# A change to a kernel

A Trainium2 kernel in raw Bass. Each change is traced through the code before it is run; then its result is given, and at the end why.

## The kernel

This version passes the check below. Parts that the changes do not touch are left out, as marked.

~~~python
import math
import concourse.bass as bass
from concourse import mybir
from contextlib import ExitStack
class Chain:
    def __init__(self, engine, done):
        self.engine, self.done, self.base, self.n, self.per, self.turn = engine, done, 0, 0, 0, 0
    def enter(self, turn, per):
        if not self.per:
            self.base += self.n
        self.turn, self.per, self.n = turn, per, 0
    def leave(self, turns):
        assert self.n == self.per, (self.n, self.per)
        self.base, self.per, self.turn, self.n = self.base + turns * self.per, 0, 0, 0
    def __call__(self, instruction):
        instruction.then_inc(self.done, 1)
        self.n += 1
        self.engine.wait_ge(self.done, self.turn * self.per + (self.base + self.n))
def await_turn(engine, sem, turn, per, value):
    if isinstance(turn, int):
        if per * turn + value > 0:
            engine.wait_ge(sem, per * turn + value)
    else:
        engine.wait_ge(sem, turn * per + value)
def gnn_moe_kernel(nc, x, src, dst, edge_weight, gnn_w, gate_w, gate_b, w1, b1, w2, b2, gamma, beta, out):
    fp32, bf16, i32, u32, i16 = mybir.dt.float32, mybir.dt.bfloat16, mybir.dt.int32, mybir.dt.uint32, mybir.dt.int16
    ALU, ACT, AX = mybir.AluOpType, mybir.ActivationFunctionType, mybir.AxisListType
    ds = bass.ds
    P = 128
    N, D = x.shape
    NE = src.shape[0]
    EX, _, F = w1.shape
    EPS = 1e-5
    NB = D // P
    NW = -(-N // P)
# ... lines 36 to 38 left out
    NP = NW * P
# ... lines 40 to 44 left out
    assert P * COLS >= NE > (P - 1) * COLS
    RESTE = NE - (P - 1) * COLS
    RG = 16
    SP_ = 32
    KR = SP_ // RG
    KG = 2 * KR
    QC = P * KG
    assert 2 * P * SP_ >= P * CT + NW * (RG - 1)
    PIECES = 3
# ... lines 54 to 63 stand in the diff
    FB = F // P
    MAXT = 2 * NP // P + EX
    NWT = MAXT // 2 + 1
    CAP = NP + P
    RW = 264
    TOKEN, CHOICE = D, D + 1
    slots_dram = nc.dram_tensor("slots", [EX * CAP, RW], fp32).ap()
    y_dram = nc.dram_tensor("expert_out", [2 * NP + 5 * P, D], fp32).ap()
    xn_dram = nc.dram_tensor("xn_rows", [NP, D], fp32).ap()
    recs_dram = nc.dram_tensor("edge_groups", [GROWS + NC * QC, 2 * RG], fp32).ap()
    ctx = ExitStack()
    with ctx:
        def sb(name, shape, dt):
            return ctx.enter_context(nc.sbuf_tensor(name, shape, dt))
        def bank(name, shape, dt=fp32):
            return ctx.enter_context(nc.psum_tensor(name, shape, dt))
        def sem(name):
            return ctx.enter_context(nc.semaphore(name))
# ... lines 82 to 89 stand in the diff
        upper = sb("upper", [P, P], bf16)
        ones_b = sb("ones_b", [P, P], bf16)
        nil = sb("nil", [P, D], bf16)
        x1 = sb("x1", [P, NWT, D], fp32)
        rstd2 = sb("rstd2", [P, NWT], fp32)
        shift2 = sb("shift2", [P, NWT], fp32)
# ... lines 96 to 98 left out
        gate_sb = sb("gate_sb", [P, NB, EX], fp32)
        gate_bb = sb("gate_bb", [P, EX], fp32)
        b1_cols = sb("b1_cols", [P, EX * FB], fp32)
        gathering = ctx.enter_context(ExitStack())
        def sb(name, shape, dt):
            return gathering.enter_context(nc.sbuf_tensor(name, shape, dt))
# ... lines 105 to 112 stand in the diff
            return prepare.enter_context(nc.sbuf_tensor(name, shape, dt))
        b1_rows = sb("b1_rows", [EX * FB, P], fp32)
        w_rows = sb("w_rows", [P, NB, D], fp32)
        src_i = sb("src_i", [P, COLS], i32)
        dst_e = sb("dst_e", [P, COLS], i32)
        wgt_e = sb("wgt_e", [P, COLS], fp32)
        win_i = sb("win_i", [P, COLS], i32)
        low_i = sb("low_i", [P, COLS], i32)
# ... lines 121 to 124 left out
        assert 3 * (TT + GR) * 4 >= VALUES * COLS * 2
        pieces = tables[:].rearrange("p q e -> p (q e)")[:, 0:VALUES * COLS // 2].bitcast(bf16).rearrange("p (e v b) -> p e v b", v=VALUES, b=2)
# ... lines 127 to 138 left out
        wmask = sb("wmask", [P, NW, NC], fp32)
        gw = sb("gw", [P, NW, NC], fp32)
        iota_wi = gw[:].bitcast(i32)
        padded = iota_wi.rearrange("p w c -> p (w c)")
        gsum = sb("gsum", [P, NW], fp32)
        wsum = sb("wsum", [P, NW], fp32)
# ... lines 145 to 151 stand in the diff
        dest_i = sb("dest_i", [P, KG, NC], i32)
        slot_i, row_n = (there[:].rearrange("p (t c) -> p t c", t=CT) for there in (win_i, src_i))
        RP, RJ, RM = 3, 2, 3
        place_at = 0
        def again(*shape):
            nonlocal place_at
# ... lines 158 to 171 left out
        recs = again(NC * KG, 2 * RG).rearrange("p (c k) (f s) -> p c k f s", c=NC, f=2)
        rec_rows = again(TBLK, P // RG, 2 * RG).rearrange("p b g (f s) -> p b g f s", f=2)
# ... lines 174 to 176 left out
        code_i = again(1, TT).bitcast(i32).rearrange("p a t -> p (a t)")
# ... lines 178 to 184 left out
        xn = [sb("xn", [P, WB, D], fp32), x1[:, NW:NW + WB, :]]
        zeros = x1[:, NW + WB:NWT, :]
        ZW = GROWS // P * 2 * RG // 4
        assert ZW <= (NWT - NW - WB) * D
        bk = [bank(f"bank{i}", [P, 512]) for i in range(8)]
        sums_at = [[bk[4 + q], bk[2 + q]] for q in range(2)]
# ... lines 191 to 200 left out
        dve_own = sem("dve_own")
        dve_steps = sem("dve_steps")
        act_steps = sem("act_steps")
        pe_steps = sem("pe_steps")
        pool_steps = sem("pool_steps")
        sp_steps = sem("sp_steps")
# ... lines 207 to 240 left out
        with nc.Block() as block:
            @block.sync
            def _(sp):
                def edges(to, given, there):
                    sp.dma_start(to[0:112, :], given[0:112 * COLS].rearrange("(p e) -> p e", e=COLS)).then_inc(there, 16)
                    sp.dma_start(to[112:P - 1, :], given[112 * COLS:(P - 1) * COLS].rearrange("(p e) -> p e", e=COLS)).then_inc(there, 16)
                    sp.dma_start(to[P - 1:P, 0:RESTE], given[(P - 1) * COLS:NE].rearrange("(p e) -> p e", p=1)).then_inc(there, 16)
# ... lines 248 to 251 left out
                for t in range(WT - 1):
                    sp.dma_start(x1[:, t * WB:(t + 1) * WB, :],
# ... lines 254 to 258 left out
                sp.dma_start(x1[0:LASTW, NW - 1, :], x[(NW - 1) * P:N, :]).then_inc(x_in[WT - 1], 16)
# ... lines 260 to 281 left out
            def _(pool):
# ... lines 283 to 300 left out
                pool.memset(x1[:, NW - 1, :], 0.0).then_inc(pads_set, 1)
# ... lines 302 to 316 left out
            def _(act):
# ... lines 318 to 339 left out
                for k, (numbers, unit) in enumerate(((low_i, 1.0), (code, 256.0), (dst_e, 65536.0))):
                    act.wait_ge(code_ready, k + 1)
                    act.activation(pieces[:, :, 2 * k, :], by_two(numbers), ACT.Copy, scale=unit).then_inc(pieces_set, 1)
                act.wait_ge(wgt_in, 48)
                act.activation(pieces[:, :, 1, :], by_two(wgt_e), ACT.Copy).then_inc(pieces_set, 1)
                act.wait_ge(left_ready, 1)
                act.activation(pieces[:, :, 3, :], by_two(wgt_e), ACT.Copy).then_inc(pieces_set, 1)
                deviations(0)
                deviations(1)
                for t in range(WT):
                    if t == 3:
                        act.wait_ge(placed, 1)
                        for h, rows in enumerate((iota_f, iota_next)):
                            act.activation(iota_rows[:, h * P:(h + 1) * P, :], rows[:, :, None].to_broadcast([P, P, 2]), ACT.Copy).then_inc(rows_set, 1)
# ... lines 354 to 356 left out
                act.wait_ge(w_t, NB)
                for b in range(NB):
                    act.activation(wT[:, b, :], bk[6][:, b * D:(b + 1) * D], ACT.Copy).then_inc(wT_ready, 1)
                act.wait_ge(b1_turned, 1)
                act.activation(b1_cols[:], bk[7][:, 0:EX * FB], ACT.Copy).then_inc(b1_taken, 1)
                act.wait_ge(rec_rows_in, 16 * TBLK)
                for b in range(TBLK):
                    m = min(P, TT - b * P)
                    act.activation(by_field[0:m, b, :, :].rearrange("p f (g s) -> p f g s", s=RG),
                                   rec_rows[0:m, b, :, :, :].rearrange("p g f s -> p f g s"), ACT.Copy).then_inc(fields_parted, 1)
            @block.vector
            def _(dve):
                link = Chain(dve, dve_own)
                v = nc.vector
                def factors(t):
# ... lines 372 to 374 left out
                    v.tensor_tensor(shift[:, these], minus_mean[:, these], rstd[:, these], ALU.mult).then_inc(shift_ready, 1)
                def mark(a):
                    c0, c1 = PARTS[a]
                    n = c1 - c0
                    for t0 in range(0, CT, 14):
                        v.tensor_tensor(hot[a][:, t0:t0 + 14, :, :],
                                        win_b[:, t0:t0 + 14, None, c0:c1].to_broadcast([P, 14, NW, n]),
                                        iota_w[:, None, :, 0:n].to_broadcast([P, 14, NW, n]), ALU.is_equal).then_inc(hot_ready[a], 1)
                def starts(a):
                    c0, c1 = PARTS[a]
                    n = c1 - c0
                    before, totals = (bk[2 * a + i][:, 0:NW * n] for i in range(2))
                    pad = padded[:, 0:NW * n]
                    dve.wait_ge(totals_ready[a], 2)
                    link(v.tensor_scalar(pad, totals, float(RG - 1), None, ALU.add))
                    link(v.tensor_scalar(pad, pad, RG.bit_length() - 1, None, ALU.arith_shift_right))
                    link(v.tensor_copy(groups[:, c0:c1, :], pad.rearrange("p (w c) -> p c w", c=n)))
                    link(v.tensor_tensor_scan(gend[:, c0:c1, :].rearrange("p c w -> p (c w)"), cmask[:, c0:c1, :].rearrange("p c w -> p (c w)"),
                                              groups[:, c0:c1, :].rearrange("p c w -> p (c w)"), 0.0, ALU.mult, ALU.add))
                    v.tensor_copy(gstart[:, c0:c1, NW], gend[:, c0:c1, NW - 1])
                    link(v.tensor_tensor(gstart[:, c0:c1, 0:NW], gend[:, c0:c1, :], groups[:, c0:c1, :], ALU.subtract))
                    link(v.scalar_tensor_tensor(cum[a][:, 2 * CB - 1, :, :], gstart[:, c0:c1, 0:NW].rearrange("p c w -> p w c"), float(RG),
                                                before.rearrange("p (w c) -> p w c", c=n), ALU.mult, ALU.add))
                added = numbers = 0
                def place(a):
                    nonlocal added, numbers
# ... lines 401 to 403 left out
                    for t in range(CT):
                        if t > 0:
                            dve.wait_ge(cum_added, added + t)
# ... lines 407 to 409 left out
                        if t % CB == CB - 1:
                            dve.wait_ge(cum_added, added + t + 1)
                            these, at = slice(t + 1 - CB, t + 1), (t + 1 - CB) % (2 * CB)
                            v.tensor_tensor(h16[:, these, :, :].rearrange("p t w c -> p (t w c)"), hot[a][:, these, :, :].rearrange("p t w c -> p (t w c)"),
                                            cum[a][:, at:at + CB, :, :].rearrange("p t w c -> p (t w c)"), ALU.mult).then_inc(numbered, 1)
                    added += CT
# ... lines 416 to 424 left out
                    link(v.tensor_scalar(row, slot, SP_.bit_length() - 1, None, ALU.arith_shift_right))
# ... lines 426 to 428 left out
                def destinations():
                    for c in range(NC):
                        v.memset(delta[:, c, NW:NW + 1], float(JUNK + c * QC))
                    link(v.tensor_copy(gw[:], groups[:].rearrange("p c w -> p w c")))
                    link(v.tensor_reduce(gsum[:], gw[:], AX.X, ALU.add))
                    link(v.tensor_scalar(wsum[:], gsum[:], float(LEAST), None, ALU.max))
                    link(v.tensor_tensor_scan(wend[:], ones[:, 0:NW], wsum[:], 0.0, ALU.mult, ALU.add))
                    link(v.tensor_tensor(wstart[:], wend[:], wsum[:], ALU.subtract))
                    link(v.tensor_tensor_scan(gpos.rearrange("p w c -> p (w c)"), wmask[:].rearrange("p w c -> p (w c)"),
                                              gw[:].rearrange("p w c -> p (w c)"), 0.0, ALU.mult, ALU.add))
                    link(v.tensor_tensor(gpos, gpos, gw[:], ALU.subtract))
                    link(v.tensor_tensor(gpos, gpos, wstart[:, :, None].to_broadcast([P, NW, NC]), ALU.add))
                    link(v.tensor_tensor(delta[:, :, 0:NW], gpos.rearrange("p w c -> p c w"), gstart[:, :, 0:NW], ALU.subtract))
                    v.tensor_copy(step[:, :, 0:1], delta[:, :, 0:1])
                    link(v.tensor_tensor(step[:, :, 1:NW + 1], delta[:, :, 1:NW + 1], delta[:, :, 0:NW], ALU.subtract))
                    for k in range(KG):
                        s = v.scalar_tensor_tensor(passed[:, k, :, :].rearrange("p c w -> p (c w)"), gstart[:].rearrange("p c w -> p (c w)"),
                                                   q_f[:, k:k + 1], step.rearrange("p c w -> p (c w)"), ALU.is_le, ALU.mult)
                    link(s)
                    link(v.tensor_reduce(dest_f[:], passed, AX.X, ALU.add))
# ... lines 449 to 463 stand in the diff
                    if n >= RP:
                        dve.wait_ge(permuted, n - RP + 1)
                    v.tensor_tensor(rowhot[n % RP], iota_rows[:, None, :, :].to_broadcast([P, HB, 2 * P, 2]),
                                    row_b[:, c, ts].rearrange("p (h b) -> p h b", b=2)[:, :, None, :].to_broadcast([P, HB, 2 * P, 2]), ALU.is_equal).then_inc(rowhot_ready, 1)
                    if n >= RJ:
                        dve.wait_ge(fields_ready, n - RJ + 1)
                    v.tensor_tensor(colhot[n % RJ], iota_rows[:, None, 0:SP_, :].to_broadcast([P, HB, SP_, 2]),
                                    place_b[:, c, ts].rearrange("p (h b) -> p h b", b=2)[:, :, None, :].to_broadcast([P, HB, SP_, 2]), ALU.is_equal).then_inc(colhot_ready, 1)
                def fill(n):
# ... lines 473 to 477 left out
                    v.tensor_tensor(fields[n % RM], colhot[n % RJ][:, :, None, :, :].to_broadcast([P, HB, VALUES, SP_, 2]),
                                    pieces[:, pairs, :, None, :].to_broadcast([P, HB, VALUES, SP_, 2]),
                                    ALU.mult).then_inc(fields_ready, 1)
# ... lines 481 to 488 left out
                v.tensor_copy(iota_f[:], iota_i[:])
                v.tensor_scalar(iota_next[:], iota_i[:], float(P), None, ALU.add)
# ... lines 491 to 498 left out
                v.tensor_scalar(win_i[:], src_i[:], SH, None, ALU.arith_shift_right)
# ... lines 500 to 506 left out
                v.tensor_scalar(dst_e[:], dst_e[:], 8, None, ALU.arith_shift_right).then_inc(code_ready, 1)
                mark(1)
                dve.wait_ge(pieces_set, 4)
                v.tensor_tensor(by_two(wgt_e), by_two(wgt_e), pieces[:, :, 1, :], ALU.subtract).then_inc(left_ready, 1)
                starts(0)
                place(0)
# ... lines 513 to 515 left out
                place(1)
# ... lines 517 to 522 left out
                link(v.tensor_tensor(pieces[:, :, 5, :], by_two(wgt_e), pieces[:, :, 3, :], ALU.subtract))
# ... lines 524 to 534 left out
                v.memset(row_f[:, TT:TT + GR], 0.0)
                v.memset(wgt_f[:, TT:TT + GR], 0.0)
                v.memset(dst_i[:, TT:TT + GR], 0)
                for b in range(TBLK):
                    m = min(P, TT - b * P)
                    dve.wait_ge(recs_turned, b + 1)
                    here = slice(b * P, b * P + m)
                    v.tensor_copy(wgt_f[:, here], bk[b % 4][:, P:P + m])
                    link(v.tensor_copy(code_i[:, here], bk[b % 4][:, 0:m]))
                    dve.sem_inc(tables_ready, 1)
                    v.tensor_scalar(dst_i[:, here], code_i[:, here], SH + 1, None, ALU.arith_shift_right)
                    link(v.tensor_scalar(code_i[:, here], code_i[:, here], TWO - 1, None, ALU.bitwise_and))
                    v.tensor_copy(row_f[:, here], code_i[:, here])
            @block.tensor
            def _(pe):
                pe.wait_ge(consts, 9)
                def count(a):
                    c0, c1 = PARTS[a]
                    n = NW * (c1 - c0)
                    for t0 in range(0, CT, 14):
                        pe.wait_ge(hot_ready[a], t0 // 14 + 1)
                        for i, by in enumerate((upper, ones_b)):
                            for t in range(t0, t0 + 14):
                                s = nc.tensor.matmul(bk[2 * a + i][:, 0:n], by[:], hot[a][:, t, :, :].rearrange("p w c -> p (w c)"),
# ... lines 559 to 564 left out
                for b in range(NB):
                    for a in range(NB):
                        s = nc.tensor.transpose(bk[6][:, b * D + a * P:b * D + (a + 1) * P], w_rows[:, a, b * P:(b + 1) * P], ident[:])
                    s.then_inc(w_t, 1)
                pe.wait_ge(b1_in, 16)
                nc.tensor.transpose(bk[7][:, 0:EX * FB], b1_rows[:], ident[0:EX * FB, 0:EX * FB]).then_inc(b1_turned, 1)
# ... lines 571 to 582 left out
                for b in range(TBLK):
                    m = min(P, TT - b * P)
                    pe.wait_ge(fields_parted, b + 1)
                    if b >= 4:
                        pe.wait_ge(tables_ready, b - 3)
                    for f in range(2):
                        s = nc.tensor.transpose(bk[b % 4][:, f * P:f * P + m], by_field[0:m, b, f, :], ident[0:m, 0:m])
                    s.then_inc(recs_turned, 1)
# ... lines 591 to 614 stand in the diff
                window(w, w % 2)
            with engine.Fori(2, NW // 2) as i:
# ... lines 617 to 707 stand in the diff
                    for b in range(NB):
                        s = nc.tensor.transpose(bk[2 + q][:, b * P:(b + 1) * P], agg[q][:, b * P:(b + 1) * P], ident[:])
                    s.then_inc(agg_turned, 1)
# ... lines 711 to 737 stand in the diff
                project(NW - 1, 0)
            @block.scalar
            def _(act):
                def turned(w, q):
# ... lines 742 to 747 stand in the diff
                    act.sem_inc(act_steps, 1)
# ... lines 749 to 756 stand in the diff
            with engine.Fori(0, (WT - 3) // 2) as i:
                body(i * 2 + 1, 1, 2)
                body(i * 2 + 2, 0, 2)
            body(WT - 2, 1, 1)
            body(WT - 1, 0, 0)
        def sb(name, shape, dt):
            return ctx.enter_context(nc.sbuf_tensor(name, shape, dt))
# ... lines 764 to 769 left out
        counts_i = sb("counts_i", [1, EX], i32)
        ntiles_i = sb("ntiles_i", [1, EX], i32)
        ntiles_f = sb("ntiles_f", [1, EX], fp32)
        ends_f = sb("ends_f", [1, EX], fp32)
        tiles_i = sb("expert_tiles_i", [1, EX + 1], i32)
        w1_sb = sb("w1_sb", [P, 2, NB, F], fp32)
# ... lines 776 to 782 left out
        def load_w1(engine, e, q):
            engine.dma_start(w1_sb[:, q, :, :], w1[ds(e, 1), :, :].rearrange("e (b p) f -> p (e b) f", p=P)).then_inc(w1_in[q], 16)
        def load_w2(engine, e, q):
            engine.dma_start(w2_sb[:, q, :, :], w2[ds(e, 1), :, :].rearrange("e (b p) d -> p (e b) d", p=P)).then_inc(w2_in[q], 16)
        gate_stage = ctx.enter_context(ExitStack())
        def sb(name, shape, dt):
            return gate_stage.enter_context(nc.sbuf_tensor(name, shape, dt))
# ... lines 790 to 797 left out
        xgT = sb("xgT", [P, 2, 2, NB, P], fp32)
# ... lines 799 to 807 left out
        slot_i = sb("slot_i", [P, 2, K2], i32)
# ... lines 809 to 830 left out
        def fill(engine, q):
            engine.wait_ge(counts_ready, 1)
            with engine.Fori(0, EX // 2) as i:
                e = i * 2 + q
                count = engine.value_load(counts_i[0:1, ds(e, 1)], min_val=0, max_val=NP)
                engine.dma_start(slots_dram[ds(e * CAP + count, P), :], filler[:, q, :]).then_inc(filled[q], 16)
        with nc.Block() as block:
# ... lines 838 to 849 left out
            def _(pool):
                def body(t, q, more):
                    pool.wait_ge(slots_ready, t + 1)
                    pool.wait_ge(xr_ready, t + 1)
                    pool.sem_inc(pool_steps, 1)
                    for n in range(K2):
                        pool.indirect_dma_start(slots_dram, bass.IndirectOffsetOnAxis(ap=slot_i[:, q, n:n + 1], axis=0),
                                                xr[q][:, n // 2, :], None).then_inc(sent[q], 16)
# ... lines 858 to 861 left out
            def _(act):
# ... lines 863 to 869 left out
                def rows(t, q):
                    await_turn(act, sent[q], t, 8 * K2, -8 * K2 * q)
# ... lines 872 to 875 left out
                def body(t, q, more):
                    act.wait_ge(norm2_ready, t + 1)
                    await_turn(act, xg_turned, t, NPAIR, 0)
                    act.sem_inc(act_steps, 1)
                    for j in range(WB):
                        norm(xg[:, j, :], t, j).then_inc(xg_ready, 1)
                    for g, windows in enumerate(PAIRED):
                        n = len(windows)
                        act.wait_ge(xg_turned, t * NPAIR + (g + 1))
                        await_turn(act, gated, t, NPAIR, g - 1)
                        act.activation(xgT[:, g % 2, 0:n, :, :], bk[g % 2][:, 0:n * D].rearrange("p (w b n) -> p w b n", w=n, b=NB),
                                       ACT.Copy).then_inc(xgT_ready, 1)
                    if more > 0:
                        deviations(t + 1)
                    rows(t, q)
# ... lines 891 to 897 left out
            def _(pe):
                def turn_windows(t, g):
                    pe.wait_ge(xg_ready, t * WB + (PAIRED[g][-1] + 1))
                    await_turn(pe, xgT_ready, t, NPAIR, g - 1)
# ... lines 902 to 906 left out
                def body(t, q, more):
                    await_turn(pe, logits_taken, t, 1, 0)
                    turn_windows(t, 0)
                    for g, windows in enumerate(PAIRED):
                        if g + 1 < NPAIR:
                            turn_windows(t, g + 1)
                        pe.wait_ge(xgT_ready, t * NPAIR + (g + 1))
                        for w, j in enumerate(windows):
                            for b in range(NB):
                                s = nc.tensor.matmul(bk[2][:, j * EX:(j + 1) * EX], xgT[:, g % 2, w, b, :], gate_sb[:, b, :],
                                                     start=b == 0, stop=b == NB - 1)
                        s.then_inc(gated, 1)
                    pe.wait_ge(hot_ready, t + 1)
                    nc.tensor.matmul(bk[3][:, 0:K2 * EX], upper[:], hot[:].rearrange("p n e -> p (n e)"),
                                     start=True, stop=False, skip_group_check=True)
                    for n in range(1, K2):
                        nc.tensor.matmul(bk[3][:, n * EX:K2 * EX], ones_b[:], hot[:, 0:K2 - n, :].rearrange("p n e -> p (n e)"),
                                         start=False, stop=False, skip_group_check=True)
                    nc.tensor.matmul(bk[3][:, 0:K2 * EX].rearrange("p (n e) -> p n e", e=EX), ones_b[:],
                                     carry[:, None, :].to_broadcast([P, K2, EX]),
                                     start=False, stop=True, skip_group_check=True).then_inc(ranked, 1)
                window_turns(pe, body)
                pe.wait_ge(counted, 1)
                nc.tensor.matmul(bk[0][0:1, 0:EX], ones_b[:, 0:1], carry[:], start=True, stop=True).then_inc(counted, 1)
            @block.vector
            def _(dve):
                link = Chain(dve, gate_own)
                v = nc.vector
                def measure(t):
# ... lines 936 to 938 left out
                    dve.sem_inc(dve_steps, 1)
# ... lines 940 to 948 left out
                def body(t, q, more):
# ... lines 950 to 963 left out
                    dve.sem_inc(dve_steps, 1)
# ... lines 965 to 984 left out
                    await_turn(dve, sent[q], t, 8 * K2, -8 * K2 * q)
# ... lines 986 to 1017 left out
                v.tensor_tensor(gap[:], top2[:, :, 1], top2[:, :, 0], ALU.subtract).then_inc(gap_ready, 1)
# ... lines 1019 to 1025 left out
        def sb(name, shape, dt):
            return expert_stage.enter_context(nc.sbuf_tensor(name, shape, dt))
# ... lines 1028 to 1062 left out
        with nc.Block() as block:
            @block.sync
            def _(sp):
                def tile(i, e, q, s, lo):
                    sp.wait_ge(xt_turned, s + 1)
                    sp.wait_ge(xt_read, s + 1)
                    sp.dma_start(xt[:], slots_dram[ds((e * CAP + (s - lo) * P).with_bounds(min_val=0, max_val=EX * CAP - P), P), :]).then_inc(xt_in, 16)
# ... lines 1070 to 1075 left out
                sp.sem_inc(sp_steps, 1)
# ... lines 1077 to 1084 left out
                def tile(i, e, q, s, lo):
                    pool.wait_ge(y_ready, s + 2)
                    pool.sem_inc(pool_steps, 1)
                    with pool.If((s & 1) == 0):
                        pool.indirect_dma_start(y_dram, bass.IndirectOffsetOnAxis(ap=to_i[:, 0, :], axis=0),
                                                y_sb[:, 0, :], None).then_inc(y_sent[0], 16)
                    with pool.Else():
                        pool.indirect_dma_start(y_dram, bass.IndirectOffsetOnAxis(ap=to_i[:, 1, :], axis=0),
                                                y_sb[:, 1, :], None).then_inc(y_sent[1], 16)
                    pool.nop()
# ... lines 1095 to 1099 left out
            def _(act):
                act.sem_inc(hT_ready, 1)
                def tile(i, e, q, s, lo):
                    act.wait_ge(down_done, s + 1)
                    for f in range(FB):
                        act.wait_ge(up_done, s * FB + (f + 1))
                        act.activation(hT[:, f, :], bk[f][:, 0:P], ACT.Relu,
                                       bias=b1_cols[:, ds(e * FB + f, 1)]).then_inc(hT_ready, 1)
                    act.activation(half_of(xn2, s), half_of(x1, s), ACT.Identity,
                                   bias=shift2[:, ds(s >> 1, 1)], scale=rstd2[:, ds(s >> 1, 1)]).then_inc(xn2_ready, 1)
                def end(i, e, q, hi):
# ... lines 1111 to 1120 left out
            def _(pe):
# ... lines 1122 to 1129 left out
                def start(i, e, q):
                    pe.wait_ge(w1_in[q], i * 16 + 16)
                    pe.sem_inc(pe_steps, 1)
                def tile(i, e, q, s, lo):
                    pe.wait_ge(xtT_ready, s + 1)
                    pe.wait_ge(hT_ready, s * FB + 1)
                    for f in range(FB):
                        for b in range(NB):
                            m = nc.tensor.matmul(bk[f][:, 0:P], w1_sb[:, q, b, f * P:(f + 1) * P], xtT[:, b, :],
                                                 start=b == 0, stop=b == NB - 1)
                        m.then_inc(up_done, 1)
                    pe.wait_ge(xt_in, s * 16 + 32)
                    turn_tile()
                    pe.wait_ge(y_ready, s + 1)
                    pe.wait_ge(w2_in[q], i * 16 + 16)
                    for f in range(FB):
                        pe.wait_ge(hT_ready, s * FB + (f + 2))
                        m = nc.tensor.matmul(bk[5][:, 0:D], hT[:, f, :], w2_sb[:, q, f, :], start=f == 0, stop=f == FB - 1)
                    m.then_inc(down_done, 1)
                experts(pe, start, tile, nothing)
            @block.vector
            def _(dve):
                link = Chain(dve, expert_own)
                v = nc.vector
                def take_tile():
                    v.tensor_copy(held[:], xt[:, TOKEN:CHOICE + 1]).then_inc(xt_read, 1)
                    v.tensor_copy(xtT[:], bk[4][:, 0:D].rearrange("p (b n) -> p b n", b=NB)).then_inc(xtT_ready, 1)
# ... lines 1157 to 1164 left out
                def tile(i, e, q, s, lo):
                    dve.wait_ge(xt_read, s + 2)
                    v.tensor_scalar(other[:], held[:, 1:2], iota_f[:, ds(e, 1)], float(NP), ALU.not_equal, ALU.mult).then_inc(expert_own, 1)
                    dve.wait_ge(expert_own, s * 2 + 2)
                    dve.wait_ge(y_sent[0], (s >> 1) * 16 + 16)
                    dve.wait_ge(y_sent[1], ((s + 1) >> 1) * 16 + 16)
                    v.tensor_tensor(to_i[:, ds(s & 1, 1), :].rearrange("p a b -> p (a b)"), other[:], held[:, 0:1], ALU.add).then_inc(expert_own, 1)
                    dve.wait_ge(expert_own, s * 2 + 3)
                    dve.wait_ge(xt_turned, s + 3)
                    dve.wait_ge(up_done, s * FB + FB)
                    take_tile()
                    dve.wait_ge(down_done, s + 2)
                    v.tensor_tensor(y_sb[:, ds(s & 1, 1), :].rearrange("p a d -> p (a d)"), bk[5][:, 0:D], b2_b[:, ds(e, 1), :].rearrange("p e d -> p (e d)"), ALU.add).then_inc(y_ready, 1)
                    dve.wait_ge(xn2_ready, s + 1)
                    v.tensor_tensor(half_of(x1, s), half_of(x1, s), beta_b[:, ds((s & 1) * (D // 2), D // 2)], ALU.add)
# ... lines 1180 to 1182 left out
        def sb(name, shape, dt):
            return last_stage.enter_context(nc.sbuf_tensor(name, shape, dt))
# ... lines 1185 to 1201 left out
        last_ready = sem("last_ready")
# ... lines 1203 to 1206 left out
        with nc.Block() as block:
            @block.sync
            def _(sp):
                def load(t, q):
                    for k, (to, there) in enumerate(((ya[q], ya_in[q]), (yb[q], yb_in[q]))):
                        sp.dma_start(to[:], y_dram[ds(t * (WB * P) + k * NP, WB * P), :].rearrange("(w p) d -> p w d", p=P)).then_inc(there, 16)
                def body(t, q, more):
                    if more == 2:
                        sp.wait_ge(y_summed, t + 1)
                        load(t + 2, q)
                    if more > 0:
                        for k, (w, n) in enumerate(HALVES):
                            sp.wait_ge(out_ready, t * 2 + (k + 1))
                            sp.dma_start(out[ds(t * (WB * P) + w * P, n * P), :].rearrange("(w p) d -> p w d", p=P),
                                         o[q][:, w:w + n, :]).then_inc(out_sent[q], 16)
# ... lines 1222 to 1227 left out
                sp.wait_ge(last_ready, 1)
# ... lines 1229 to 1233 left out
            def _(act):
                def body(t, q, more):
                    act.wait_ge(mv3_ready, t + 1)
                    act.activation(std3[:], mv3[:, :, 1], ACT.Sqrt, bias=eps[:]).then_inc(std3_ready, 1)
                    act.wait_ge(norm3_ready, t + 1)
                    for j in range(WB):
                        s = act.activation(o[q][:, j, :], o[q][:, j, :], ACT.Identity, bias=sh3[:, j:j + 1], scale=rs3[:, j:j + 1])
                        if j + 1 in (HALVES[1][0], WB):
                            s.then_inc(yn_ready, 1)
                window_turns(act, body)
            @block.gpsimd
            def _(pool):
                def body(t, q, more):
                    for k, (w, n) in enumerate(HALVES if more else [(0, LATE)]):
                        here = o[q][:, w:w + n, :]
                        pool.wait_ge(yn_ready, t * 2 + (k + 1))
                        pool.tensor_tensor(here, here, gamma_b[:, None, :].to_broadcast([P, n, D]), ALU.mult).then_inc(scaled, 1)
                        pool.wait_ge(scaled, t * 2 + (k + 1))
                        pool.sem_inc(pool_steps, 1)
                        pool.tensor_tensor(here, here, x1[:, ds(t * WB + w, n), :], ALU.add).then_inc(out_ready, 1)
                window_turns(pool, body)
            @block.vector
            def _(dve):
                link = Chain(dve, last_own)
                v = nc.vector
                def add_first(t, q):
                    dve.wait_ge(ya_in[q], t * 8 + (16 - 8 * q))
                    dve.sem_inc(dve_steps, 1)
# ... lines 1262 to 1265 left out
                def body(t, q, more):
# ... lines 1267 to 1271 left out
                    await_turn(dve, out_sent[q], t, 16, -16 * q)
                    dve.sem_inc(dve_steps, 1)
# ... lines 1274 to 1280 left out
                    dve.sem_inc(dve_steps, 1)
# ... lines 1282 to 1285 left out
                    await_turn(dve, yn_ready, t, 2, 0)
# ... lines 1287 to 1297 left out
                dve.sem_inc(last_ready, 1)
# ... lines 1299 to 1320 left out
~~~

## The check

Each version is built for the chip and then run in the instruction-level simulator with its race detector on. The run must end, and the outputs must be finite and agree with the reference within bounds. A version can fail by a data race, a semaphore race, a deadlock, NaN or inf, wrong values, a read of memory that it has not written, or a refusal by the build. The simulator fills memory that was never written with NaN and refuses most reads of bytes that still belong to an earlier tile.

## Change 1, to the kernel above

~~~diff
--- before.py
+++ after.py
@@ -54,10 +54,10 @@
     PARTS = [(0, 4), (4, 14)]
     TB = 14
     TWO = 2 * P
-    LEAST = 3 * P // RG
+    LEAST = 4 * P // RG
     NBATCH = CT // TB
-    GR = 16
-    TT = -(-(-(-NE // P) + 3 * NW + 1) // GR) * GR
+    GR = 32
+    TT = -(-(-(-NE // P) + 4 * NW + 1) // GR) * GR
     TBLK = -(-TT // P)
     GROWS = TT * (P // RG)
     JUNK = GROWS
@@ -82,8 +82,8 @@
         ones = sb("ones", [P, P], fp32)
         ident = sb("ident", [P, P], fp32)
         iota_i = sb("iota_i", [P, P], i32)
-        iota_f = sb("iota_f", [P, P], fp32)
-        iota_next = sb("iota_next", [P, P], fp32)
+        iota_two = sb("iota_two", [P, 2 * P], fp32)
+        iota_f, iota_next = (iota_two[:, h * P:(h + 1) * P] for h in range(2))
         part_i = sb("part_i", [P, 1], i32)
         part_f = sb("part_f", [P, 1], fp32)
         eps = sb("eps", [P, 1], fp32)
@@ -105,8 +105,7 @@
         wT = sb("wT", [P, NB, D], fp32)
         tables = sb("tables", [P, 3, TT + GR], fp32)
         dst_i, row_f, wgt_f = tables[:, 0, :].bitcast(i32), tables[:, 1, :], tables[:, 2, :]
-        first_i = sb("first_i", [1, NW + 1], i32)
-        tail_i = sb("tail_i", [1, NW], i32)
+        quad_i = sb("quad_i", [1, NW + 1], i32)
         rings_i = sb("rings_i", [1, 1], i32)
         prepare = ctx.enter_context(ExitStack())
         def sb(name, shape, dt):
@@ -145,7 +144,7 @@
         wend = sb("wend", [P, NW], fp32)
         wstart = sb("wstart", [P, NW], fp32)
         wend_i = sb("wend_i", [1, NW], i32)
-        size_i = sb("size_i", [1, NW], i32)
+        last_i = sb("last_i", [1, NW], i32)
         q_i = sb("q_i", [P, KG], i32)
         q_f = sb("q_f", [P, KG], fp32)
         dest_f = sb("dest_f", [P, KG, NC], fp32)
@@ -449,15 +448,13 @@
                     link(v.tensor_tensor(dest_f[:], dest_f[:], q_f[:, :, None].to_broadcast([P, KG, NC]), ALU.add))
                     v.tensor_copy(dest_i[:], dest_f[:]).then_inc(dest_ready, 1)
                     tile_shift = (P // RG).bit_length() - 1
-                    v.memset(first_i[:, 0:1], 0)
+                    v.memset(quad_i[:, 0:1], 1)
                     link(v.tensor_copy(wend_i[:], wend[0:1, :]))
-                    link(v.tensor_scalar(first_i[:, 1:NW + 1], wend_i[:], tile_shift, None, ALU.arith_shift_right))
-                    link(v.tensor_tensor(size_i[:], first_i[:, 1:NW + 1], first_i[:, 0:NW], ALU.subtract))
-                    link(v.tensor_scalar(size_i[:], size_i[:], 1.0, None, ALU.subtract))
-                    link(v.tensor_scalar(size_i[:], size_i[:], 1, None, ALU.arith_shift_right))
-                    v.scalar_tensor_tensor(tail_i[:], size_i[:], 2.0, first_i[:, 0:NW], ALU.mult, ALU.add)
-                    link(v.tensor_scalar(rings_i[:], first_i[:, NW:NW + 1], float(GR), None, ALU.add))
+                    link(v.tensor_scalar(last_i[:], wend_i[:], tile_shift, None, ALU.arith_shift_right))
+                    link(v.tensor_scalar(rings_i[:], last_i[:, NW - 1:NW], float(GR), None, ALU.add))
                     v.tensor_scalar(rings_i[:], rings_i[:], GR.bit_length() - 1, None, ALU.arith_shift_right)
+                    link(v.tensor_scalar(last_i[:], last_i[:], 2, None, ALU.arith_shift_right))
+                    v.tensor_scalar(quad_i[:, 1:NW + 1], last_i[:], 2.0, 1.0, ALU.mult, ALU.add)
                 def hots(n):
                     c, b = divmod(n, NBATCH)
                     ts = slice(b * TB, (b + 1) * TB)
@@ -591,24 +588,25 @@
         prepare.close()
         def sb(name, shape, dt):
             return gathering.enter_context(nc.sbuf_tensor(name, shape, dt))
-        hbuf = sb("hbuf", [P, GR, D], fp32)
+        PR = GR // 2
+        hbuf = sb("hbuf", [P, 1 + PR, 2, D], fp32)
         ix = sb("ix", [P, GR], i32)
-        picks = [sb(f"pick{q}", [P, P], fp32) for q in range(4)]
+        marks = sb("marks", [P, 2, GR], fp32)
+        picks = sb("picks", [P, 2, 2, 2 * P], fp32)
         agg = [sb(f"agg{q}", [P, D], fp32) for q in range(2)]
         aggT = [sb(f"aggT{q}", [P, NB, P], fp32) for q in range(2)]
-        gathered = [sem(f"gathered{k}") for k in range(GR)]
-        ix_in = [sem(f"ix_in{h}") for h in range(2)]
-        rows_in = sem("rows_in")
+        gathered = [sem(f"gathered{j}") for j in range(PR)]
+        ix_set = sem("ix_set")
+        marks_set = sem("marks_set")
         pick_ready = sem("pick_ready")
+        pair_in = sem("pair_in")
         used = sem("used")
-        last_ready = sem("last_pick_ready")
         closed = sem("closed")
         agg_ready = sem("agg_ready")
         agg_turned = sem("agg_turned")
         aggT_ready = sem("aggT_ready")
         projected = sem("projected")
         x1_added = sem("x1_added")
-        BIAS = 2
         HALF = GR // 2
         def window_pairs(engine, window):
             for w in range(4):
@@ -617,91 +615,71 @@
                 window(i * 2, 0)
                 window(i * 2 + 1, 1)
             window(NW - 1, 0)
-        def window_tiles(engine, w):
-            first = engine.value_load(first_i[0:1, ds(w, 1)], min_val=0, max_val=TT)
-            tail = engine.value_load(tail_i[0:1, ds(w, 1)], min_val=2, max_val=TT)
-            end = engine.value_load(first_i[0:1, ds(w + 1, 1)], min_val=3, max_val=TT)
-            return first, tail, end
+        def ring_turns(engine, body):
+            rings = engine.value_load(rings_i[0:1, 0:1], min_val=2, max_val=TT // GR)
+            body(0)
+            with engine.Fori(1, rings) as i:
+                body(i)
         with nc.Block() as block:
             @block.sync
             def _(sp):
-                def load_ix(i, h):
-                    sp.dma_start(ix[:, h * HALF:(h + 1) * HALF], dst_i[:, ds(i * GR + h * HALF, HALF)]).then_inc(ix_in[h], 16)
                 def body(i):
-                    for k in range(GR):
-                        sp.wait_ge(gathered[k], i * 16 + 16)
-                        sp.sem_inc(rows_in, 1)
-                        if k % HALF == HALF - 1:
-                            load_ix(i + 1, k // HALF)
-                rings = sp.value_load(rings_i[0:1, 0:1], min_val=2, max_val=TT // GR)
-                for h in range(2):
-                    load_ix(0, h)
-                body(0)
-                with sp.Fori(1, rings) as i:
-                    body(i)
-                for h in range(2):
-                    sp.wait_ge(ix_in[h], rings * 16 + 16)
-                sp.sem_inc(sp_steps, 1)
+                    for j in range(PR):
+                        sp.wait_ge(gathered[j], i * 32 + 32)
+                        sp.wait_ge(pick_ready, i * PR + (j + 1))
+                        sp.sem_inc(pair_in, 1)
+                ring_turns(sp, body)
             @block.gpsimd
             def _(pool):
                 def body(i):
-                    for k in range(GR):
-                        if k % HALF == 0:
-                            pool.wait_ge(ix_in[k // HALF], i * 16 + 16)
-                        await_turn(pool, used, i, GR, k + 1 + BIAS - GR)
+                    for j in range(PR):
+                        if j % (PR // 2) == 0:
+                            pool.wait_ge(ix_set, i * 2 + (j // (PR // 2) + 1))
+                        await_turn(pool, used, i, PR, j + 1 - PR)
                         pool.sem_inc(pool_steps, 1)
-                        pool.indirect_dma_start(hbuf[:, k, :], None, xn_dram,
-                                                bass.IndirectOffsetOnAxis(ap=ix[:, k:k + 1], axis=0)).then_inc(gathered[k], 16)
-                rings = pool.value_load(rings_i[0:1, 0:1], min_val=2, max_val=TT // GR)
-                body(0)
-                with pool.Fori(1, rings) as i:
-                    body(i)
+                        for k in range(2):
+                            pool.indirect_dma_start(hbuf[:, 1 + j, k, :], None, xn_dram,
+                                                    bass.IndirectOffsetOnAxis(ap=ix[:, 2 * j + k:2 * j + k + 1], axis=0)).then_inc(gathered[j], 16)
+                ring_turns(pool, body)
             @block.vector
             def _(dve):
-                link = Chain(dve, dve_own)
                 v = nc.vector
-                def pick(s, n, q):
-                    rows = (iota_f, iota_next)[q]
-                    return v.tensor_scalar(picks[n][:], rows[:], row_f[:, ds(s, 1)], wgt_f[:, ds(s, 1)], ALU.is_equal, ALU.mult)
-                def add(w):
-                    dve.wait_ge(projected, w + 1)
-                    here = x1[:, ds(w, 1), :].rearrange("p w d -> p (w d)")
-                    v.tensor_tensor(here, here, bk[4 + add.q][:, 0:D], ALU.add).then_inc(x1_added, 1)
-                def window(w, q):
-                    first, tail, end = window_tiles(dve, w)
-                    with dve.Fori(first, tail, 2) as s:
+                def number(i, h):
+                    v.tensor_copy(ix[:, h * HALF:(h + 1) * HALF], dst_i[:, ds(i * GR + h * HALF, HALF)]).then_inc(ix_set, 1)
+                def body(i):
+                    if isinstance(i, int):
+                        number(0, 0)
+                        number(0, 1)
+                    else:
+                        dve.wait_ge(pick_ready, i * PR)
+                        dve.sem_inc(dve_steps, 1)
+                    v.tensor_copy(marks[:], tables[:, 1:3, ds(i * GR, GR)]).then_inc(marks_set, 1)
+                    dve.wait_ge(marks_set, i + 1)
+                    dve.sem_inc(dve_steps, 1)
+                    for j in range(PR):
+                        await_turn(dve, used, i, PR, j - 1)
+                        dve.sem_inc(dve_steps, 1)
                         for k in range(2):
-                            dve.wait_ge(used, s + (k + 1))
-                            dve.sem_inc(dve_steps, 1)
-                            pick(s + k, k, q).then_inc(pick_ready, 1)
-                    with dve.Fori(0, end - tail) as j:
-                        dve.wait_ge(used, tail + j * 2 + 1)
-                        dve.sem_inc(dve_steps, 1)
-                        pick((tail + j).with_bounds(min_val=0, max_val=TT - 1), 2, q).then_inc(pick_ready, 1)
-                    await_turn(dve, closed, w, 1, 0)
-                    pick(end, 3, q).then_inc(last_ready, 1)
-                    if not isinstance(w, int) or w >= 3:
-                        add.q = 1 - q
-                        add(w - 3)
-                window(0, 0)
-                window(1, 1)
-                window(2, 0)
-                with dve.Fori(1, NW // 2) as i:
-                    window(i * 2 + 1, 1)
-                    window(i * 2 + 2, 0)
-                for w in range(NW - 3, NW):
-                    add.q = w % 2
-                    add(w)
+                            s = v.tensor_scalar(picks[:, j % 2, k, :], iota_two[:], marks[:, 0, 2 * j + k:2 * j + k + 1],
+                                                marks[:, 1, 2 * j + k:2 * j + k + 1], ALU.is_equal, ALU.mult)
+                        s.then_inc(pick_ready, 1)
+                        if j == 2 and not isinstance(i, int):
+                            number(i, 1)
+                        if j == PR // 2 + 2:
+                            number(i + 1, 0)
+                ring_turns(dve, body)
             @block.tensor
             def _(pe):
-                def add(s, q, k):
-                    return nc.tensor.matmul(bk[q][:, 0:D], picks[k][:], hbuf[:, ds(s & (GR - 1), 1), :].rearrange("p k d -> p (k d)"),
-                                            start=False, stop=False, skip_group_check=True)
-                def tile(s, q, k):
-                    pe.wait_ge(rows_in, s + 1)
-                    pe.wait_ge(pick_ready, s + 1)
-                    pe.sem_inc(pe_steps, 1)
-                    add(s, q, k).then_inc(used, 1)
+                def quad(s, q):
+                    place = s & (PR - 1)
+                    for j in range(2):
+                        pe.wait_ge(pair_in, s + j)
+                        pe.sem_inc(pe_steps, 1)
+                        for k in range(2):
+                            m = nc.tensor.matmul(bk[q][:, 0:D], picks[:, j, k, q * P:(q + 1) * P],
+                                                 hbuf[:, ds(place + j, 1), k, :].rearrange("p s d -> p (s d)"),
+                                                 start=False, stop=False, skip_group_check=True)
+                        yield m
                 def turn(w, q):
                     pe.wait_ge(agg_ready, w + 1)
                     await_turn(pe, aggT_ready, w, 1, -1)
@@ -711,27 +689,25 @@
                 def project(w, q):
                     pe.wait_ge(aggT_ready, w + 1)
                     await_turn(pe, x1_added, w, 1, -1)
+                    nc.tensor.matmul(bk[4 + q][:, 0:D], ident[:], x1[:, ds(w, 1), :].rearrange("p w d -> p (w d)"), start=True, stop=False)
                     for b in range(NB):
-                        s = nc.tensor.matmul(bk[4 + q][:, 0:D], aggT[q][:, b, :], wT[:, b, :], start=b == 0, stop=b == NB - 1)
+                        s = nc.tensor.matmul(bk[4 + q][:, 0:D], aggT[q][:, b, :], wT[:, b, :], start=False, stop=b == NB - 1)
                     s.then_inc(projected, 1)
                 def window(w, q):
-                    first, tail, end = window_tiles(pe, w)
+                    first = pe.value_load(quad_i[0:1, ds(w, 1)], min_val=1, max_val=TT // 2)
+                    end = pe.value_load(quad_i[0:1, ds(w + 1, 1)], min_val=3, max_val=TT // 2)
                     await_turn(pe, agg_ready, w, 1, -1)
                     nc.tensor.matmul(bk[q][:, 0:D], nil[:, 0:P], nil[:], start=True, stop=False, skip_group_check=True)
-                    with pe.Fori(first, tail, 2) as s:
-                        for k in range(2):
-                            tile(s + k, q, k)
-                    with pe.Fori(tail, end) as s:
-                        tile(s, q, 2)
-                    pe.wait_ge(rows_in, end + 1)
-                    pe.wait_ge(last_ready, w + 1)
-                    pe.sem_inc(pe_steps, 1)
-                    add(end, q, 3).then_inc(closed, 1)
+                    with pe.Fori(first, end, 2) as s:
+                        for m in quad(s, q):
+                            m.then_inc(used, 1)
+                    for m in quad(end, q):
+                        pass
+                    m.then_inc(closed, 1)
                     if not isinstance(w, int) or w >= 1:
                         turn(w - 1, 1 - q)
                     if not isinstance(w, int) or w >= 2:
                         project(w - 2, q)
-                pe.sem_inc(used, BIAS)
                 window_pairs(pe, window)
                 turn(NW - 1, 0)
                 project(NW - 2, 1)
@@ -742,6 +718,9 @@
                     act.wait_ge(agg_turned, w + 1)
                     await_turn(act, projected, w, 1, -1)
                     act.activation(aggT[q][:], bk[2 + q][:, 0:D].rearrange("p (b n) -> p b n", b=NB), ACT.Copy).then_inc(aggT_ready, 1)
+                def added(w, q):
+                    act.wait_ge(projected, w + 1)
+                    act.activation(x1[:, ds(w, 1), :].rearrange("p w d -> p (w d)"), bk[4 + q][:, 0:D], ACT.Copy).then_inc(x1_added, 1)
                 def window(w, q):
                     act.wait_ge(closed, w + 1)
                     await_turn(act, agg_turned, w, 1, -1)
@@ -749,8 +728,12 @@
                     act.activation(agg[q][:], bk[q][:, 0:D], ACT.Copy).then_inc(agg_ready, 1)
                     if not isinstance(w, int) or w >= 1:
                         turned(w - 1, 1 - q)
+                    if not isinstance(w, int) or w >= 2:
+                        added(w - 2, q)
                 window_pairs(act, window)
                 turned(NW - 1, 0)
+                added(NW - 2, 1)
+                added(NW - 1, 0)
         gathering.close()
         def window_turns(engine, body):
             body(0, 0, 2)
~~~

### Trace

1. The diff in order.
 - LEAST goes from 24 to 32 groups, GR from 16 to 32, and TT gains 4*NW instead of 3*NW. This resizes `tables`, `recs_dram` and ZW.
 - `iota_f` and `iota_next` become halves of `iota_two`.
 - `first_i` and `tail_i` become `quad_i`; `size_i` becomes `last_i`. `rings_i` is computed from `last_i`.
 - The gather stage gets `hbuf` [P,17,2,D], `marks`, and `picks` [P,2,2,256]. Its semaphores are now `gathered[16]`, `ix_set`, `marks_set` and `pair_in`.
 - SP forwards pairs, Pool gathers pairs, and DVE fills `ix`, `marks` and `picks` ring by ring.
 - PE works by quads. `project` starts with an identity matmul of x1.
 - ACT writes x1 from bk[4+q] in place of DVE.

2. `iota_two`. `v.tensor_copy(iota_f[:], iota_i[:])` and the `iota_next` tensor_scalar fill columns 0..127 and 128..255 under the half names. The picks read all 256 columns one block later. Written before read.

3. Quad table. `last_i = wend >> 3` is the tile that holds a window's end, and `quad_i[w+1] = 2*(last>>2)+1`. With ends at, say, 134 and 268 groups, the tiles are 16 and 33, the quads 4 and 8, and `quad_i` is 1, 9, 17. Does every window run at least one full quad? Each adds at least 32 groups, which is 4 tiles, so `last>>2` rises by at least 1. Can a quad hold rows of w and w+2, whose parity is equal? w+2 begins at least 32 groups after w ends, hence in a later quad. `rings_i` is linked before `last_i` is shifted in place, so it sees the unshifted tile. These numbers hold.

4. Table bounds. Padding adds at most 32 groups per window, so `last` is at most ceil(NE/P)+4*NW, which is at most TT-1. TT is a multiple of 32. `rings = (last+32)>>5` covers tile `last`. The last `number(i+1, 0)` reads dst_i up to TT+16, inside TT+GR. ZW becomes TT/2; N, NE and EX are not printed, so the assert cannot be evaluated. The total for the `again` region is also left out.

5. hbuf slots. Pool writes pair p to slot 1+p%16. For s=1, PE reads place 1 and 2, which are pairs 0 and 1. For s=15 it reads 15 and 16, and for s=17 again 1 and 2. The highest slot is 16 of 17. PE waits `pair_in >= s+j`: 1 and 2 for s=1, exactly pairs 0 and 1. SP increments it only after `gathered[j] >= i*32+32`, the full count of both DMAs, and after `pick_ready`. The Trainium skill's DMA page says only the full count shows that the data landed, and that count is what is awaited.

6. ix reuse. Ring 0 sets both halves, so `ix_set` is 2. At j=10, after `used >= 9`, half 0 is rewritten; pairs 0..7 have been consumed, hence gathered. At ring 1, j=2, after `used >= 17`, half 1 is rewritten; pairs 8..15 are consumed. Pool waits for 3 at pair 16 and for 4 at pair 24. Pair 16's own wait on `used` is only `used >= 1`, and `ix_set` at 3 needs `used >= 9`, which pairs of ring 0 supply, so no cycle arises here. `marks` is rewritten only after `pick_ready >= 16i`, and the picks wait for `marks_set`.

7. picks reuse in the middle. Pair p goes to slot p%2 after `used >= p-1`. A window closing at quad Q reads pairs 2Q and 2Q+1 without incrementing. Their picks need `used >= 2Q-1` and `2Q`, which the quads before Q supply. The next window reads the same quad and then increments `used` twice. An overwrite therefore follows both readers.

8. Projection. `project(w)` waits `x1_added >= w-1`, so bank 4+q of w-2 has been read. ACT's `added(w)` waits `projected >= w+1`, after the identity matmul has read x1[w], and only then writes it. In window w, ACT takes `closed`, then `agg_turned`, then `projected >= w-1`; PE supplies these in the same order. In the tail, `project(NW-1)` needs `x1_added >= NW-2`, which `added(NW-3)` inside window NW-1 gives. The group starts with start=True and ends with stop on b=NB-1. No race and no cycle.

9. The end of the stream. How far does `used` rise? Only `for m in quad(s, q): m.then_inc(used, 1)` raises it. Over all windows that covers quads 0..Qend-1, giving 2*Qend. The last window's `quad(end, q)` increments only `closed`, and no next window reads that quad again. After `window_pairs` PE runs only `turn`, `project`, `project`. The initial `pe.sem_inc(used, BIAS)` is removed too.

10. What does the last ring ask for? Pool's highest wait is 16*(rings-1). Since rings-1 = last//32, this is at most 2*Qend, so Pool finishes. DVE however runs `for j in range(PR)` over the whole ring with `await_turn(dve, used, i, PR, j - 1)`, up to 16*rings-2. That is met only if 2*Qend >= 16*rings-2, which means Qend is the last of its ring's eight quads.

11. Example: last = 823 gives Qend = 205, rings = 26 and a final `used` of 410. The last ring has i=25 and pairs 400..415. Pair 411 waits 410 and passes. Pair 412 waits 411, which never comes. DVE stops there, and SP waits for ever on `pick_ready >= 413`. The old DVE code built picks only for tiles up to each window's end, so its unused ring tail asked for none. Could the tail be avoided by `rings_i`? It rounds up to whole rings of 32 tiles and nothing cuts the last body short. Only an end in the eighth quad of the ring escapes, and no printed line aligns the total so.

12. Weighing. Buffers, bounds, banks and window handover are ordered by the lines in steps 3 to 8. Space in the left-out carve-outs is an unproved, smaller risk of a build refusal. The fault met in running is the last ring's picks waiting for pairs that PE never releases, on every schedule, for seven of eight positions of the final quad. The forecast is a hang at the end of the gather block.

Verdict before the run: it deadlocks (chance of passing: 9 in 100).

### Result

The version deadlocked.

~~~text
DeadlockException: Deadlock detected!
simulate(): machine quiescent with 5 timeline(s) still parked — deadlock:
  The program has branches, so an instruction said to be still to come may never run.
  Core 0: DVE is stuck at I-4404 (EventSemaphore, just before kernel.py:663): used (Sem176) is 410 and must be >= 411. Everything found on this core that adds to it has run; PE I-5186 (Matmult, kernel.py:679) is the last in program order.
  Core 0: ACT is stuck at I-5346 (EventSemaphore, just before kernel.py:848): barrier_Pool_Activation_PE_DVE_SP_release (Sem97) is 0 and must be >= 1. PL I-5355 (EventSemaphore) would add 4, but comes 1 instruction after I-5354, where PL is stuck; 3 more instructions would add to it.
  Core 0: PL is stuck at I-5354 (EventSemaphore): barrier_Pool_Activation_PE_DVE_SP_gather (Sem96) is 2 and must be >= 4. ACT I-7060 (Drain) would add 1, but comes 185 instructions after I-5346, where ACT is stuck; 13 more instructions would add to it.
  Core 0: SP is stuck at I-3898 (EventSemaphore): pick_ready (Sem174) is 412 and must be >= 413. DVE I-4322 (TensorScalarPtr, kernel.py:663) adds 1 on each pass of its loop, and DVE is stuck in that loop at I-4404; 15 more instructions would add to it.
  Core 0: PE is stuck at I-5348 (EventSemaphore, just before kernel.py:887): barrier_Pool_Activation_PE_DVE_SP_release (Sem97) is 0 and must be >= 1. PL I-5355 (EventSemaphore) would add 4, but comes 1 instruction after I-5354, where PL is stuck; 3 more instructions would add to it.
~~~

## Trying a fix

Steps 9 to 11 found this: DVE stuck with `used` at 410 needing 411, SP with `pick_ready` at 412 needing 413. PE must release the ring's tail after its last matmul; `number(i + 1, 0)` then also needs proof that `ix` was read.

~~~diff
--- before.py
+++ after.py
@@ -667,4 +667,6 @@
                             number(i, 1)
                         if j == PR // 2 + 2:
+                            dve.wait_ge(pair_in, i * PR + PR // 2)
+                            dve.sem_inc(dve_steps, 1)
                             number(i + 1, 0)
                 ring_turns(dve, body)
@@ -710,4 +712,6 @@
                         project(w - 2, q)
                 window_pairs(pe, window)
+                pe.wait_ge(closed, NW)
+                pe.sem_inc(used, PR - 2)
                 turn(NW - 1, 0)
                 project(NW - 2, 1)
~~~

`used` ends at 2*Qend+14, at least the last wait 16*rings-2; here 424 against 414. `closed >= NW` puts the release after the last reads of `picks`. The wait on `pair_in` needs only pairs whose gathers and picks are already released, so it adds no cycle, and it protects `ix` when the final quad lies early in its ring. What remains is a fault in values or in a later block that the hang hid; PE and ACT had already reached the block's barrier. Chance of passing: 85 in 100.

The patched version failed with a data race.

~~~text
RaceCondition: Single-core race (core 0)
WRITE(picks) without proper synchronization with prior op WRITE(picks) which is DVE instruction #1425, but this WRITE is only synchronized with DVE instructions through #1424.
Prior Instruction I-4409 : DVE TensorScalarPtr out=[dt.float32@picks_set:[[1024, 128], [1, 256]]] in=[dt.float32@iota_two_set:[[256, 128], [1, 256]], dt.float32@marks_set+24:[[64, 128], [1, 1]], dt.float32@marks_set+56:[[64, 128], [1, 1]]] op0=AluOpType.is_equal reverse0=False op1=AluOpType.mult reverse1=False apply_transpose=False is_tensor_scalar_addr=False is_scalar_tensor_tensor=False is_tensor_tensor_scan=False negate_second_output=False 
[cut]
~~~

### A second try, on top of the first

The hang is gone, but the first patch fell short: it lost an ordering that it had not replaced. The named prior write has `marks` offsets 24 and 56, so it is `j` = 12, `k` = 0 of a ring, into slot 0 of `picks`; `j` = 14 writes that slot next. The message is cut before the later write. For consumed pairs, `used` comes from a matmul that waited on `pair_in`, and SP raises `pair_in` after `pick_ready`, so a wait on `used` also proved the older pick written. The added `pe.sem_inc(used, PR - 2)` waits only on `closed` and says nothing of picks past the final quad. DVE must therefore wait for its own pick two pairs back: before pair p, `pick_ready` at p-1 counts pairs 0 to p-2. Putting that wait beside the `used` wait covers every unused pair.

~~~diff
--- before.py
+++ after.py
@@ -659,4 +659,5 @@
                     for j in range(PR):
                         await_turn(dve, used, i, PR, j - 1)
+                        await_turn(dve, pick_ready, i, PR, j - 1)
                         dve.sem_inc(dve_steps, 1)
                         for k in range(2):
~~~

At `j` = 14 DVE now waits for `pick_ready` at 16*i+13, which counts the pick at `j` = 12 and, as the engine works in order, its `k` = 0 write too. DVE has issued those picks already, so no cycle arises. `ix` is covered by the `pair_in` wait, `marks` by its wait at the ring's start. A fault in values or in a later block could still show, though few unordered accesses remain in this stage. Chance of passing: 86 in 100.

The patched version passed the check.

The run confirms the three hunks together: the block ends without a race and values agree (not run on a chip). They cure the fault. The forecast "What remains is a fault in values or in a later block" was false: the race was in this block. The `pair_in` wait, untested alone, adds order only where the final quad is among the first three of its ring; here quad 205 is the sixth, so this run does not test the need for that wait. The tail's picks now wait for the last window to close.

## Why change 1 failed

The code's own counting decides the hang: a count no remaining increment can reach parks its waiter. Before the change, DVE and PE looped over the same tile bounds. A chip would hang too (not run): the Trainium skill's page on debugging hangs names an unsatisfiable wait as a cause. The race's rule: a bulk `sem_inc` proves only what its issuer has waited for or drained, so tail writes to one slot need their own wait or an explicit drain.

The trace in hindsight. The forecast was right, and steps 9 to 11 decided it. Step 11's example fits the run: 823>>2 = 205 and (823+32)>>5 = 26; any `last` from 820 to 823 would give the same stop.

Step 10's claim that Pool finishes holds in this run, where its highest wait on `used` is 400. As a general claim it is false, because it leaves out Pool's wait on `ix_set`. With the final quad first in its ring, `used` would end at 16*(rings-1), DVE would stop at j = 2 before `number(i, 1)`, and Pool would stop at j = 8. The forecast does not rest on that claim.

The doubt of steps 4 and 12 about the assert on ZW and the left-out carve-outs is settled, since the build accepted the kernel and the simulator ran it. The trace named no second fault. Steps 6 and 7 read a consumed pair out of each count of `used`; that holds while only the quads' matmuls raise it. The bulk increment ends this for the tail, so the patched version adds waits on `pick_ready` and `pair_in` there.

To carry over. When a producer changes from per-window loops to whole rounded-up rings, compare its largest wait in the last ring with the final count that the consumer reaches, leaving out uses that raise another semaphore. If a bulk increment then releases the tail, check which completions the old count had proved.
